# A change to a kernel

A Trainium2 kernel in Tile for eight cores. Each change is traced through the code before it is run; then its result is given, and at the end why.

## The inputs

From the reference program:

~~~python
kernel_name = 'mk_seq_postln_d1_jaxref_r4_a0f94d'
_drawn_inputs = setup_float32
def setup_float32(seed: int=0):
    np.random.seed(seed)
    _w = jnp.asarray
    def _L0_attn_setup():
        import math
        import jax, jax.numpy as jnp
        import numpy as np
        D = 256
        NH = 16
        DH = D // NH
        def _rope(q, k, base=10000.0):
            half = q.shape[-1] // 2
            freqs = jnp.arange(half, dtype=q.dtype) / half
            theta = 1.0 / base ** freqs
            t = jnp.arange(q.shape[-2], dtype=q.dtype)
            ang = t[:, None] * theta[None, :]
            cos = jnp.cos(ang)[None, None, :, :]
            sin = jnp.sin(ang)[None, None, :, :]
            def rot(x):
                x1, x2 = (x[..., :half], x[..., half:])
                return jnp.concatenate([x1 * cos - x2 * sin, x1 * sin + x2 * cos], axis=-1)
            return (rot(q), rot(k))
        key = jax.random.key(0)
        k1, k2, k3 = jax.random.split(key, 3)
        x = jax.random.normal(k1, (2, 512, D), dtype=jnp.float32)
        s = 1.0 / math.sqrt(D)
        W_qkv = jax.random.normal(k2, (D, 3 * D), dtype=jnp.float32) * s
        W_o = jax.random.normal(k3, (D, D), dtype=jnp.float32) * s
        return {'x': x, 'W_qkv': W_qkv, 'W_o': W_o}
    _L0_attn_in = _L0_attn_setup()
    def _L0_ffn_setup():
        import jax, jax.numpy as jnp
        import numpy as np
        IN_DIM = 256
        OUT_DIM = 256
        NUM_EXPERTS = 8
        TOP_K = 2
        key = jax.random.key(0)
        ks = jax.random.split(key, 5)
        s = 1.0 / np.sqrt(IN_DIM)
        x = jax.random.normal(ks[0], (4, 512, IN_DIM), dtype=jnp.float32)
        Wg = jax.random.uniform(ks[1], (IN_DIM, NUM_EXPERTS), jnp.float32, -s, s)
        bg = jnp.zeros((NUM_EXPERTS,), jnp.float32)
        We = jax.random.uniform(ks[2], (NUM_EXPERTS, OUT_DIM, IN_DIM), jnp.float32, -s, s)
        be = jax.random.uniform(ks[3], (NUM_EXPERTS, OUT_DIM), jnp.float32, -s, s)
        return {'x': x, 'Wg': Wg, 'bg': bg, 'We': We, 'be': be}
    _L0_ffn_in = _L0_ffn_setup()
    _d = {'L0_attn_x': _L0_attn_in['x'], 'L0_attn_W_qkv': _L0_attn_in['W_qkv'], 'L0_attn_W_o': _L0_attn_in['W_o'], 'L0_ffn_Wg': _L0_ffn_in['Wg'], 'L0_ffn_bg': _L0_ffn_in['bg'], 'L0_ffn_We': _L0_ffn_in['We'], 'L0_ffn_be': _L0_ffn_in['be']}
    _x0 = _d['L0_attn_x']
    _d['L0_attn_x'] = jax.random.normal(jax.random.fold_in(jax.random.key(0), 1), (16, 1024, 256), dtype=_x0.dtype)
    del _x0
    return _d
def setup_float32(seed=0):
    import zlib
    import numpy as np
    out = dict(_drawn_inputs(seed))
    spreads = {'L0_ffn_bg': (0.0, 0.1)}
    factors = {}
    for name, (base, spread) in spreads.items():
        noise = np.random.default_rng([zlib.crc32(name.encode()), seed]).standard_normal(out[name].shape)
        drawn = base * np.exp(spread * noise) if base else spread * noise
        out[name] = jnp.asarray(drawn.astype(out[name].dtype))
    for name, factor in factors.items():
        out[name] = (out[name] * factor).astype(out[name].dtype)
    return out
def setup_inputs():
    return {k: jnp.asarray(v).astype(jnp.bfloat16) for k, v in setup_float32(0).items()}
~~~

## The kernel

This version passes the check below.

~~~python
import numpy as np
import ml_dtypes
import concourse.bass as bass
import concourse.tile as tile
from concourse import mybir
from concourse.mybir import ActivationFunctionType as AF
from concourse.mybir import AluOpType as ALU
BF = mybir.dt.bfloat16
F32 = mybir.dt.float32
NB, T, D, NH, NE = 2, 1024, 256, 16, 8
NT = T // 128
ET = mybir.EngineType
ORDERED = {ET.PE, ET.DVE, ET.Activation, ET.Pool}
def input_shard_spec():
    return {"L0_attn_x": (("core_a", "core_b", "hbm"), None, None)}
def _const_table():
    p = np.arange(128)
    d = p % 16
    theta = 1.0 / (10000.0 ** ((d % 8) / 8.0))
    ang = np.arange(T)[None, :] * theta[:, None]
    cos = np.cos(ang)
    sin = np.where(d < 8, -1.0, 1.0)[:, None] * np.sin(ang)
    ident = np.eye(128)
    ix = np.zeros((128, 2, 136))
    ix[:, 0, 0:128] = ident
    ix[:, 1, 8:136] = ident
    small = np.concatenate([ident, ix.reshape(128, -1)], axis=1)
    even = ((p // 16) % 2 == 0).astype(np.float64)
    msk = np.stack([even, 1.0 - even], axis=1)
    return (
        np.concatenate([small, msk], axis=1).astype(ml_dtypes.bfloat16),
        np.concatenate([cos, sin], axis=1).astype(ml_dtypes.bfloat16),
    )
def kernel(tc, ins, outs):
    nc = tc.nc
    x_in, wqkv_in, wo_in = ins["L0_attn_x"], ins["L0_attn_W_qkv"], ins["L0_attn_W_o"]
    wg_in, bg_in, we_in, be_in = ins["L0_ffn_Wg"], ins["L0_ffn_bg"], ins["L0_ffn_We"], ins["L0_ffn_be"]
    out = outs[0]
    small_np, cs_np = _const_table()
    small_d = nc.inline_tensor(small_np, name="small_consts")
    cs_d = nc.inline_tensor(cs_np, name="rope_consts")
    PSUM = bass.MemoryType.PSUM
    with (
        tc.tile_pool(name="const", bufs=1) as cp,
        tc.tile_pool(name="work", bufs=3) as wp,
        tc.tile_pool(name="probs", bufs=22) as pp,
        tc.tile_pool(name="dram", bufs=1, space=bass.MemoryType.DRAM) as dp,
        tc.tile_pool(name="ps_s", bufs=3, space=PSUM) as ps_s,
        tc.tile_pool(name="ps_m", bufs=2, space=PSUM) as ps_m,
    ):
        wq = cp.tile([128, 2, 768], BF, name="wqkv")
        wsw = cp.tile([128, 2, 512], BF, name="wsw")
        sm = cp.tile([128, 128 + 272 + 2], BF, name="sm")
        cs = cp.tile([128, 2, T], BF, name="cs")
        wox = cp.tile([128, 2, 264], BF, name="wox")
        wo = cp.tile([128, 2, 256], BF, name="wo")
        wg = cp.tile([128, 2, NE], BF, name="wg")
        be = cp.tile([NE, D], BF, name="be")
        bgr = cp.tile([1, NE], BF, name="bgr")
        weT = cp.tile([128, 2, NE, D], BF, name="weT")
        xv = [x_in[b].rearrange("(t p) d -> p t d", p=128) for b in range(NB)]
        xs = {}
        for b, c in ((0, 0), (0, 1), (0, 2), (0, 3), (1, 0), (1, 1), (1, 2), (1, 3)):
            if c % 2 == 0:
                xt = pp.tile([128, 2, 2, D], BF, tag="p", name="x")
            xs[b, c] = xt[:, c % 2]
        we_nat = [pp.tile([128, 2, 2, D], BF, tag="p", name="we") for _ in range(4)]
        nc.sync.dma_start(out=xs[0, 0], in_=xv[0][:, 0:2, :])
        nc.scalar.dma_start(out=wq[:], in_=wqkv_in[:, :].rearrange("(k p) o -> p k o", p=128))
        nc.sync.dma_start(out=sm[:], in_=small_d[:, :])
        nc.scalar.dma_start(out=cs[:], in_=cs_d[:, :].rearrange("p (c t) -> p c t", c=2))
        for c in range(1, 4):
            nc.sync.dma_start(out=xs[0, c], in_=xv[0][:, 2 * c : 2 * c + 2, :])
        nc.sync.dma_start(out=wo[:], in_=wo_in[:, :].rearrange("(k p) o -> p k o", p=128))
        nc.sync.dma_start(out=wg[:], in_=wg_in[:, :].rearrange("(k p) e -> p k e", p=128))
        nc.sync.dma_start(out=be[:], in_=be_in[:, :])
        nc.sync.dma_start(out=bgr[:], in_=bg_in[:].unsqueeze(0))
        wev = we_in[:, :, :].rearrange("e (c p) i -> p e c i", p=128)
        for i in range(4):
            nc.sync.dma_start(out=we_nat[i][:], in_=wev[:, 2 * i : 2 * i + 2, :, :])
        for c in range(4):
            nc.sync.dma_start(out=xs[1, c], in_=xv[1][:, 2 * c : 2 * c + 2, :])
        ident = sm[:, 0:128]
        ix = sm[:, 128:400].rearrange("p (k o) -> p k o", k=2)
        mskb = sm[:, 400:402]
        msk = cp.tile([128, 2], F32, name="msk")
        neg1 = cp.tile([128, 128], BF, name="neg1")
        warm = cp.tile([128, 1], F32, name="warm")
        mhalf = cp.tile([128, 1], F32, name="mhalf")
        gs = cp.tile([128, 2, NE], F32, name="gs")
        nc.gpsimd.memset(neg1[:], -1.0)
        nc.gpsimd.memset(mhalf[:], -0.5)
        nc.vector.memset(warm[:], 0.0)
        nc.scalar.activation(warm[:], warm[:], AF.Exp)
        xT = [cp.tile([128, 2, T], BF, name=f"xT{b}") for b in range(NB)]
        qT = [cp.tile([128, 2, T], BF, name=f"qT{b}") for b in range(NB)]
        kM = [[cp.tile([128, 2, T], BF, name=f"k{m}{b}") for m in range(2)] for b in range(NB)]
        va = [cp.tile([128, NT, NH, 17], BF, name=f"va{b}") for b in range(NB)]
        for b in range(NB):
            nc.gpsimd.memset(va[b][:, :, :, 16:17], 1.0)
        rden = cp.tile([128, NB * NT, NH], F32, name="rden")
        obuf = cp.tile([128, NB * NT, D], BF, name="obuf")
        every = cp.tile([128, 8, NB * NT, D], BF, name="every")
        wv = wq[:, :, 0:512].rearrange("p k (h s d) -> p k h s d", s=2, d=8)
        sv = wsw[:].rearrange("p k (h s d) -> p k h s d", s=2, d=8)
        for k in range(2):
            nc.vector.tensor_copy(sv[:, k, :, 0, :], wv[:, k, :, 1, :])
            nc.vector.tensor_copy(sv[:, k, :, 1, :], wv[:, k, :, 0, :])
        nc.vector.tensor_copy(msk[:], mskb)
        def flush_late():
            while late:
                ent = late.pop(0)
                if advance(ent) is None:
                    posts.remove(ent)
        def mtile(shape, dtype, name):
            if longs[0] + len(late) >= 2:
                flush_late()
            return ps_m.tile(shape, dtype, tag="m", name=name)
        def rstd(dst, mv):
            nc.vector.tensor_scalar(out=dst[:], in0=mv[:, 1:2], scalar1=1e-5, scalar2=None, op0=ALU.add)
            nc.gpsimd.tensor_tensor(out=dst[:], in0=dst[:], in1=mhalf[:], op=ALU.pow)
        def qkv(b, c):
            early = b == 0 and c == 0
            sl = slice(c * 256, (c + 1) * 256)
            tp = mtile([128, 2, 256], BF, "tp")
            for i in range(2):
                for k in range(2):
                    nc.tensor.transpose(tp[:, k, i * 128 : (i + 1) * 128], xs[b, c][:, i, k * 128 : (k + 1) * 128], ident)
            if early:
                nc.scalar.copy(xT[b][:, :, sl], tp[:])
            else:
                nc.vector.tensor_copy(xT[b][:, :, sl], tp[:])
            yield 270, 1
            for g in range(2):
                for s in range(2):
                    ps = mtile([128, 2, 256], F32, "ab")
                    col = s * 256 + g * 128
                    for v, w in ((0, wq), (1, wsw)):
                        for k in range(2):
                            nc.tensor.matmul(ps[:, v, :], lhsT=w[:, k, col : col + 128], rhs=xT[b][:, k, sl], start=k == 0, stop=k == 1)
                    tt = wp.tile([128, 2, 256], BF, tag="rt", name="rt", bufs=3)
                    nc.vector.tensor_tensor(out=tt[:], in0=ps[:], in1=cs[:, :, sl], op=ALU.mult)
                    if s == 0:
                        nc.vector.tensor_tensor(out=qT[b][:, g, sl], in0=tt[:, 0, :], in1=tt[:, 1, :], op=ALU.add)
                    else:
                        kr = wp.tile([128, 256], BF, tag="kr", name="kr", bufs=3)
                        nc.vector.tensor_tensor(out=kr[:], in0=tt[:, 0, :], in1=tt[:, 1, :], op=ALU.add)
                        for m in range(2):
                            nc.vector.tensor_scalar(out=kM[b][m][:, g, sl], in0=kr[:], scalar1=msk[:, m : m + 1], scalar2=None, op0=ALU.mult)
                    yield 530, 0
            ps = mtile([128, 2, 256], F32, "vp")
            for i in range(2):
                t = 2 * c + i
                for k in range(2):
                    nc.tensor.matmul(ps[:, i, :], lhsT=xT[b][:, k, t * 128 : (t + 1) * 128], rhs=wq[:, k, 512:768], start=k == 0, stop=k == 1)
            nc.vector.tensor_copy(va[b][:, 2 * c : 2 * c + 2, :, 0:16], ps[:].rearrange("p i (h d) -> p i h d", d=16))
            yield 530, 0
        def prep():
            for e in range(NE):
                tp = mtile([128, 2, 256], BF, "wt")
                for oc in range(2):
                    for k in range(2):
                        nc.tensor.transpose(tp[:, k, oc * 128 : (oc + 1) * 128], we_nat[e // 2][:, e % 2, oc, k * 128 : (k + 1) * 128], ident)
                nc.vector.tensor_copy(weT[:, :, e, :], tp[:])
                yield 270, 0
        def prep_gate():
            woT = wp.tile([128, 2, 256], BF, name="woT", bufs=1)
            tp = mtile([128, 2, 256], BF, "wt")
            for oc in range(2):
                for k in range(2):
                    nc.tensor.transpose(tp[:, oc, k * 128 : (k + 1) * 128], wo[:, k, oc * 128 : (oc + 1) * 128], ident)
            nc.vector.tensor_copy(woT[:], tp[:])
            nc.vector.tensor_copy(wox[:, :, 0:128], wo[:, :, 0:128])
            nc.vector.tensor_copy(wox[:, :, 136:264], wo[:, :, 128:256])
            nc.vector.tensor_copy(ix[:, 0, 128:136], wg[:, 0, :])
            nc.vector.tensor_copy(ix[:, 1, 0:8], wg[:, 1, :])
            yield 270, 1
            ps = mtile([128, 2, 2, NE], F32, "gp")
            for k in range(2):
                for oc in range(2):
                    nc.tensor.matmul(ps[:, 0, k, :], lhsT=woT[:, oc, k * 128 : (k + 1) * 128], rhs=wg[:, oc, :], start=oc == 0, stop=oc == 1)
            nc.vector.tensor_copy(wox[:, :, 128:136], ps[:, 0])
            yield 110, 0
            ps = mtile([128, 2, NE], F32, "gp2")
            for k in range(2):
                nc.tensor.matmul(ps[:, 0, :], lhsT=neg1[:], rhs=wg[:, k, :], start=k == 0, stop=k == 1)
            nc.tensor.matmul(ps[:, 1, :], lhsT=neg1[0:1, :], rhs=bgr[0:1, :], start=True, stop=True)
            nc.vector.tensor_copy(gs[:], ps[:])
            yield 80, 0
        def pv_work(b, t, P):
            while longs[0]:
                yield 0, 1
            pv = mtile([128, NH, 17], F32, "pv")
            longs[0] += 1
            for hi, h in enumerate([0, 1, 2, 3, 8, 9, 10, 11, 4, 5, 6, 7, 12, 13, 14, 15]):
                g, j, par = h // 8, (h % 8) // 2, h % 2
                for kb in range(t + 1):
                    nc.tensor.matmul(pv[:, h, :], lhsT=P[kb][j // 2][:, j % 2, g * 2 + par, :], rhs=va[b][:, kb, h, :], start=kb == 0, stop=kb == t)
                if hi < NH - 1:
                    yield 18 * (t + 1), 0
            bt = b * NT + t
            nc.vector.reciprocal(rden[:, bt, :], pv[:, :, 16])
            ybf = wp.tile([128, NH, 16], BF, name="ybf")
            nc.vector.tensor_tensor(out=ybf[:], in0=pv[:, :, 0:16], in1=rden[:, bt, :].unsqueeze(2).to_broadcast([128, NH, 16]), op=ALU.mult)
            longs[0] -= 1
            posts.append([post_work(b, t, ybf), unit[0] + 1])
            yield 18 * (t + 1), 0
        def post_work(b, t, ybf):
            bt = b * NT + t
            yf = ybf[:].rearrange("p h d -> p (h d)")
            tp = mtile([128, 2, 128], BF, "yt")
            for k in range(2):
                nc.tensor.transpose(tp[:, k, :], yf[:, k * 128 : (k + 1) * 128], ident)
            yT = wp.tile([128, 2, 128], BF, name="yT")
            nc.vector.tensor_copy(yT[:], tp[:])
            yield 140, 1
            r = mtile([128, 264], F32, "r")
            tsl = slice(t * 128, (t + 1) * 128)
            for k in range(2):
                nc.tensor.matmul(r[:, k * 128 : k * 128 + 136], lhsT=xT[b][:, k, tsl], rhs=ix[:, k, :], start=k == 0, stop=False, skip_group_check=True)
            for k in range(2):
                nc.tensor.matmul(r[:], lhsT=yT[:, k, :], rhs=wox[:, k, :], start=False, stop=k == 1, skip_group_check=True)
            st = wp.tile([128, 2, 6], F32, name="st")
            mv = wp.tile([128, 2], F32, name="mv")
            rs = wp.tile([128, 1], F32, name="rs")
            nc.vector.bn_stats(st[:, 0, :], r[:, 0:128])
            nc.vector.bn_stats(st[:, 1, :], r[:, 136:264])
            nc.vector.bn_aggr(mv[:], st[:])
            rstd(rs, mv)
            lg = wp.tile([128, NE], F32, name="lg")
            nc.vector.scalar_tensor_tensor(out=lg[:], in0=gs[:, 0, :], scalar=mv[:, 0:1], in1=r[:, 128:136], op0=ALU.mult, op1=ALU.add)
            yield 420, -1
            x1 = wp.tile([128, 256], BF, name="x1")
            nc.vector.tensor_scalar(out=x1[:, 0:128], in0=r[:, 0:128], scalar1=mv[:, 0:1], scalar2=rs[:], op0=ALU.subtract, op1=ALU.mult)
            nc.vector.tensor_scalar(out=x1[:, 128:256], in0=r[:, 136:264], scalar1=mv[:, 0:1], scalar2=rs[:], op0=ALU.subtract, op1=ALU.mult)
            nc.vector.scalar_tensor_tensor(out=lg[:], in0=lg[:], scalar=rs[:], in1=gs[:, 1, :], op0=ALU.mult, op1=ALU.subtract)
            m8 = wp.tile([128, 8], F32, name="m8")
            nc.vector.max(m8[:], lg[:])
            nm = wp.tile([128, 1], F32, name="nm")
            nc.vector.tensor_scalar(out=nm[:], in0=m8[:, 0:1], scalar1=-1.0, scalar2=None, op0=ALU.mult)
            ge = wp.tile([128, NE], F32, name="ge")
            nc.scalar.activation(ge[:], lg[:], AF.Exp, bias=nm[:], scale=1.0)
            yield 0, 1
            gsum = wp.tile([128, 1], F32, name="gsum")
            gw = wp.tile([128, NE], F32, name="gw")
            nc.vector.scalar_tensor_tensor(out=gw[:], in0=lg[:], scalar=m8[:, 1:2], in1=ge[:], op0=ALU.is_ge, op1=ALU.mult, accum_out=gsum[:])
            nc.vector.reciprocal(gsum[:], gsum[:])
            gb = wp.tile([128, NE], BF, name="gb")
            nc.vector.tensor_scalar(out=gb[:], in0=gw[:], scalar1=gsum[:], scalar2=None, op0=ALU.mult)
            yield 0, 1
            x1p = mtile([128, 3, 128], BF, "x1p")
            for k in range(2):
                nc.tensor.transpose(x1p[:, k, :], x1[:, k * 128 : (k + 1) * 128], ident)
            nc.tensor.transpose(x1p[0:NE, 2, :], gb[:], ident)
            gT = wp.tile([NE, 128], BF, name="gT")
            nc.vector.tensor_copy(gT[:], x1p[0:NE, 2, :])
            x1T = wp.tile([128, 2, 128], BF, name="x1T")
            nc.vector.tensor_copy(x1T[:], x1p[:, 0:2, :])
            gd = dp.tile([NE, 128], BF, name=f"gd{bt}", tag=f"gd{bt}")
            nc.sync.dma_start(out=gd[:], in_=gT[:])
            G = wp.tile([128, NE, 128], BF, name="G")
            nc.sync.dma_start(out=G[:], in_=gd[:].unsqueeze(0).to_broadcast([128, NE, 128]))
            yield 210, 4
            xg = wp.tile([128, 2, NE, 128], BF, name="xg", bufs=2)
            nc.vector.tensor_tensor(
                out=xg[:],
                in0=x1T[:].unsqueeze(2).to_broadcast([128, 2, NE, 128]),
                in1=G[:].unsqueeze(1).to_broadcast([128, 2, NE, 128]),
                op=ALU.mult,
            )
            yield 0, 1
            finish_gen(prep_box[0])
            while longs[0]:
                yield 0, 1
            yp = mtile([128, 256], F32, "yp")
            longs[0] += 1
            nc.tensor.matmul(yp[:], lhsT=gT[:], rhs=be[:], start=True, stop=False, skip_group_check=True)
            for k in range(2):
                nc.tensor.matmul(yp[:, k * 128 : (k + 1) * 128], lhsT=x1T[:, k, :], rhs=ident, start=False, stop=False, skip_group_check=True)
            for e in range(NE):
                for k in range(2):
                    nc.tensor.matmul(yp[:], lhsT=xg[:, k, e, :], rhs=weT[:, k, e, :], start=False, stop=e == NE - 1 and k == 1, skip_group_check=True)
                if e % 2 == 1 and e < NE - 1:
                    yield 530, 0
            st2 = wp.tile([128, 6], F32, name="st2")
            mv2 = wp.tile([128, 2], F32, name="mv2")
            rs2 = wp.tile([128, 1], F32, name="rs2")
            nc.vector.bn_stats(st2[:], yp[:])
            nc.vector.bn_aggr(mv2[:], st2[:])
            rstd(rs2, mv2)
            longs[0] -= 1
            yield 530, -1
            nc.vector.tensor_scalar(out=obuf[:, bt, :], in0=yp[:], scalar1=mv2[:, 0:1], scalar2=rs2[:], op0=ALU.subtract, op1=ALU.mult)
            done_tile(bt)
            yield 0, 0
        groups = [(0, 2), (2, 4), (4, 6), (6, 8), (8, 10), (10, 12), (12, 14), (14, 15), (15, 16)]
        cc_box = []
        prep_box = []
        stores = []
        ov = out[:, :, :].rearrange("(r b) (t p) d -> p r b t d", b=NB, p=128)
        def flush_stores():
            while stores:
                lo, hi = stores.pop(0)
                for t in range(lo, hi):
                    nc.sync.dma_start(out=ov[:, :, lo // NT, t % NT, :], in_=every[:, :, t, :])
        def done_tile(bt):
            for i, (lo, hi) in enumerate(groups):
                if hi - 1 == bt:
                    cc = cc_box[0]
                    inc = cc.remote_dma_broadcast_einops(every[:, :, lo:hi, :], obuf[:, lo:hi, :], remote_sem=cc.sems[i], repeat="R p t f -> S p R t f")
                    cc.wait_inc(cc.sems[i], inc, acquire=[every[:, :, lo:hi, :]])
                    flush_stores()
                    stores.append((lo, hi))
        units = [(b, t, kb) for b in range(NB) for t in range(NT) for kb in [t] + list(range(t))]
        unit = [0]
        pvq = []
        posts = []
        chores = []
        late = []
        longs = [0]
        def advance(ent):
            try:
                cost, away = next(ent[0])
            except StopIteration:
                return None
            if away > 0:
                ent[1] = unit[0] + away
            return cost, away
        def step(budget):
            spent = 0
            for ent in list(posts[:4]):
                if spent >= budget:
                    break
                while ent[1] <= unit[0] and spent < budget:
                    res = advance(ent)
                    if res is None:
                        posts.remove(ent)
                        break
                    spent += res[0]
                    if res[1] < 0:
                        late.append(ent)
                        break
            pvs = 0
            while pvq and pvq[0][1] <= unit[0] and pvs < 700 and spent < budget:
                res = advance(pvq[0])
                if res is None:
                    pvq.pop(0)
                else:
                    pvs += res[0]
                    spent += res[0]
            while chores and spent < budget:
                ent = chores[0]
                if ent[1] > unit[0]:
                    if len(chores) < 2 or chores[1][1] > unit[0]:
                        break
                    ent = chores[1]
                res = advance(ent)
                if res is None:
                    chores.remove(ent)
                else:
                    spent += res[0]
            flush_late()
            return spent
        def finish_gen(gen):
            for _ in gen:
                pass
        with tc.collective(replica_groups=[list(range(8))], shared_outs=[every[:]], sems=len(groups)) as cc, tc.manual_schedule(engines=ORDERED):
            cc_box.append(cc)
            chunks = {(b, c): qkv(b, c) for b in range(NB) for c in range(4)}
            finish_gen(chunks[(0, 0)])
            gate = prep_gate()
            prep_box.append(prep())
            chores.extend([[g, 0] for g in [gate, chunks[(0, 1)], chunks[(0, 2)], chunks[(0, 3)], prep_box[0], chunks[(1, 0)], chunks[(1, 1)], chunks[(1, 2)], chunks[(1, 3)]]])
            Ps = {}
            for u, (b, t, kb) in enumerate(units):
                unit[0] = u
                if u == 2:
                    finish_gen(gate)
                if kb == t and t % 2 == 0:
                    finish_gen(chunks[(b, t // 2)])
                st = [ps_s.tile([128, 2, 4, 128], F32, tag="s", name="s") for _ in range(2)]
                for gi in range(4):
                    g, par = gi // 2, gi % 2
                    for j in range(4):
                        rows = slice(32 * j, 32 * j + 32)
                        nc.tensor.matmul(
                            st[j // 2][:, j % 2, gi, :],
                            lhsT=kM[b][par][rows, g, kb * 128 : (kb + 1) * 128],
                            rhs=qT[b][rows, g, t * 128 : (t + 1) * 128],
                            start=True,
                            stop=True,
                        )
                P = []
                for p in range(2):
                    pt = pp.tile([128, 2, 4, 128], BF, tag="p", name="p")
                    nc.scalar.activation(pt[:], st[p][:], AF.Exp, scale=0.25)
                    if kb == t:
                        nc.gpsimd.affine_select(out=pt[:], in_=pt[:], pattern=[[0, 8], [1, 128]], compare_op=ALU.is_ge, fill=0.0, base=0, channel_multiplier=-1)
                    P.append(pt)
                Ps.setdefault((b, t), {})[kb] = P
                if (kb == t - 1) or t == 0:
                    pvq.append([pv_work(b, t, Ps.pop((b, t))), u + (2 if t else 3)])
                step(1300)
            while posts or pvq or chores:
                unit[0] += 1
                step(1e9)
            flush_stores()
~~~

## The check

Each version is built for the chip and then run in the instruction-level simulator with its race detector on. The run must end, and the outputs must be finite and agree with the reference within bounds. A version can fail by a data race, a semaphore race, a deadlock, NaN or inf, wrong values, a read of memory that it has not written, or a refusal by the build. The simulator fills memory that was never written with NaN and refuses most reads of bytes that still belong to an earlier tile. Tile gives a tile its slot at its first write; tiles of one tag take their slots in the order in which the code first writes them, while other ready work may be reordered; a deadlock over slots is found when the kernel is built.

## Change 1, to the kernel above

~~~diff
--- before.py
+++ after.py
@@ -43,7 +43,7 @@
     with (
         tc.tile_pool(name="const", bufs=1) as cp,
         tc.tile_pool(name="work", bufs=3) as wp,
-        tc.tile_pool(name="probs", bufs=22) as pp,
+        tc.tile_pool(name="probs", bufs=32) as pp,
         tc.tile_pool(name="dram", bufs=1, space=bass.MemoryType.DRAM) as dp,
         tc.tile_pool(name="ps_s", bufs=3, space=PSUM) as ps_s,
         tc.tile_pool(name="ps_m", bufs=2, space=PSUM) as ps_m,
@@ -100,27 +100,21 @@
             nc.gpsimd.memset(va[b][:, :, :, 16:17], 1.0)
         rden = cp.tile([128, NB * NT, NH], F32, name="rden")
         obuf = cp.tile([128, NB * NT, D], BF, name="obuf")
-        every = cp.tile([128, 8, NB * NT, D], BF, name="every")
+        every = dp.tile([8, NB * NT, 128, D], BF, name="every")
         wv = wq[:, :, 0:512].rearrange("p k (h s d) -> p k h s d", s=2, d=8)
         sv = wsw[:].rearrange("p k (h s d) -> p k h s d", s=2, d=8)
         for k in range(2):
             nc.vector.tensor_copy(sv[:, k, :, 0, :], wv[:, k, :, 1, :])
             nc.vector.tensor_copy(sv[:, k, :, 1, :], wv[:, k, :, 0, :])
         nc.vector.tensor_copy(msk[:], mskb)
-        def flush_late():
-            while late:
-                ent = late.pop(0)
-                if advance(ent) is None:
-                    posts.remove(ent)
         def mtile(shape, dtype, name):
-            if longs[0] + len(late) >= 2:
-                flush_late()
             return ps_m.tile(shape, dtype, tag="m", name=name)
         def rstd(dst, mv):
             nc.vector.tensor_scalar(out=dst[:], in0=mv[:, 1:2], scalar1=1e-5, scalar2=None, op0=ALU.add)
             nc.gpsimd.tensor_tensor(out=dst[:], in0=dst[:], in1=mhalf[:], op=ALU.pow)
         def qkv(b, c):
             early = b == 0 and c == 0
+            addeng = nc.vector if early else nc.gpsimd
             sl = slice(c * 256, (c + 1) * 256)
             tp = mtile([128, 2, 256], BF, "tp")
             for i in range(2):
@@ -141,10 +135,10 @@
                     tt = wp.tile([128, 2, 256], BF, tag="rt", name="rt", bufs=3)
                     nc.vector.tensor_tensor(out=tt[:], in0=ps[:], in1=cs[:, :, sl], op=ALU.mult)
                     if s == 0:
-                        nc.vector.tensor_tensor(out=qT[b][:, g, sl], in0=tt[:, 0, :], in1=tt[:, 1, :], op=ALU.add)
+                        addeng.tensor_tensor(out=qT[b][:, g, sl], in0=tt[:, 0, :], in1=tt[:, 1, :], op=ALU.add)
                     else:
                         kr = wp.tile([128, 256], BF, tag="kr", name="kr", bufs=3)
-                        nc.vector.tensor_tensor(out=kr[:], in0=tt[:, 0, :], in1=tt[:, 1, :], op=ALU.add)
+                        addeng.tensor_tensor(out=kr[:], in0=tt[:, 0, :], in1=tt[:, 1, :], op=ALU.add)
                         for m in range(2):
                             nc.vector.tensor_scalar(out=kM[b][m][:, g, sl], in0=kr[:], scalar1=msk[:, m : m + 1], scalar2=None, op0=ALU.mult)
                     yield 530, 0
@@ -203,7 +197,7 @@
             ybf = wp.tile([128, NH, 16], BF, name="ybf")
             nc.vector.tensor_tensor(out=ybf[:], in0=pv[:, :, 0:16], in1=rden[:, bt, :].unsqueeze(2).to_broadcast([128, NH, 16]), op=ALU.mult)
             longs[0] -= 1
-            posts.append([post_work(b, t, ybf), unit[0] + 1])
+            posts.append([post_work(b, t, ybf), unit[0] + 1, False])
             yield 18 * (t + 1), 0
         def post_work(b, t, ybf):
             bt = b * NT + t
@@ -220,31 +214,43 @@
                 nc.tensor.matmul(r[:, k * 128 : k * 128 + 136], lhsT=xT[b][:, k, tsl], rhs=ix[:, k, :], start=k == 0, stop=False, skip_group_check=True)
             for k in range(2):
                 nc.tensor.matmul(r[:], lhsT=yT[:, k, :], rhs=wox[:, k, :], start=False, stop=k == 1, skip_group_check=True)
+            rb = wp.tile([128, 264], F32, name="rb")
+            nc.vector.tensor_copy(rb[:, 0:128], r[:, 0:128])
+            nc.vector.tensor_copy(rb[:, 128:264], r[:, 128:264])
+            yield 420, 0
             st = wp.tile([128, 2, 6], F32, name="st")
             mv = wp.tile([128, 2], F32, name="mv")
             rs = wp.tile([128, 1], F32, name="rs")
-            nc.vector.bn_stats(st[:, 0, :], r[:, 0:128])
-            nc.vector.bn_stats(st[:, 1, :], r[:, 136:264])
+            nc.vector.bn_stats(st[:, 0, :], rb[:, 0:128])
+            nc.vector.bn_stats(st[:, 1, :], rb[:, 136:264])
+            yield 0, 0
             nc.vector.bn_aggr(mv[:], st[:])
+            yield 0, 0
             rstd(rs, mv)
+            yield 0, 0
             lg = wp.tile([128, NE], F32, name="lg")
-            nc.vector.scalar_tensor_tensor(out=lg[:], in0=gs[:, 0, :], scalar=mv[:, 0:1], in1=r[:, 128:136], op0=ALU.mult, op1=ALU.add)
-            yield 420, -1
+            nc.vector.scalar_tensor_tensor(out=lg[:], in0=gs[:, 0, :], scalar=mv[:, 0:1], in1=rb[:, 128:136], op0=ALU.mult, op1=ALU.add)
+            yield 0, 1
             x1 = wp.tile([128, 256], BF, name="x1")
-            nc.vector.tensor_scalar(out=x1[:, 0:128], in0=r[:, 0:128], scalar1=mv[:, 0:1], scalar2=rs[:], op0=ALU.subtract, op1=ALU.mult)
-            nc.vector.tensor_scalar(out=x1[:, 128:256], in0=r[:, 136:264], scalar1=mv[:, 0:1], scalar2=rs[:], op0=ALU.subtract, op1=ALU.mult)
             nc.vector.scalar_tensor_tensor(out=lg[:], in0=lg[:], scalar=rs[:], in1=gs[:, 1, :], op0=ALU.mult, op1=ALU.subtract)
+            nc.vector.tensor_scalar(out=x1[:, 0:128], in0=rb[:, 0:128], scalar1=mv[:, 0:1], scalar2=rs[:], op0=ALU.subtract, op1=ALU.mult)
+            yield 0, 0
             m8 = wp.tile([128, 8], F32, name="m8")
             nc.vector.max(m8[:], lg[:])
+            nc.vector.tensor_scalar(out=x1[:, 128:256], in0=rb[:, 136:264], scalar1=mv[:, 0:1], scalar2=rs[:], op0=ALU.subtract, op1=ALU.mult)
+            yield 0, 0
             nm = wp.tile([128, 1], F32, name="nm")
             nc.vector.tensor_scalar(out=nm[:], in0=m8[:, 0:1], scalar1=-1.0, scalar2=None, op0=ALU.mult)
+            yield 0, 0
             ge = wp.tile([128, NE], F32, name="ge")
             nc.scalar.activation(ge[:], lg[:], AF.Exp, bias=nm[:], scale=1.0)
             yield 0, 1
             gsum = wp.tile([128, 1], F32, name="gsum")
             gw = wp.tile([128, NE], F32, name="gw")
             nc.vector.scalar_tensor_tensor(out=gw[:], in0=lg[:], scalar=m8[:, 1:2], in1=ge[:], op0=ALU.is_ge, op1=ALU.mult, accum_out=gsum[:])
+            yield 0, 0
             nc.vector.reciprocal(gsum[:], gsum[:])
+            yield 0, 0
             gb = wp.tile([128, NE], BF, name="gb")
             nc.vector.tensor_scalar(out=gb[:], in0=gw[:], scalar1=gsum[:], scalar2=None, op0=ALU.mult)
             yield 0, 1
@@ -261,13 +267,17 @@
             G = wp.tile([128, NE, 128], BF, name="G")
             nc.sync.dma_start(out=G[:], in_=gd[:].unsqueeze(0).to_broadcast([128, NE, 128]))
             yield 210, 4
-            xg = wp.tile([128, 2, NE, 128], BF, name="xg", bufs=2)
-            nc.vector.tensor_tensor(
-                out=xg[:],
-                in0=x1T[:].unsqueeze(2).to_broadcast([128, 2, NE, 128]),
-                in1=G[:].unsqueeze(1).to_broadcast([128, 2, NE, 128]),
-                op=ALU.mult,
-            )
+            xg = wp.tile([128, NE, 2, 128], BF, name="xg", bufs=2)
+            def scale(i):
+                nc.vector.tensor_tensor(
+                    out=xg[:, 2 * i : 2 * i + 2],
+                    in0=x1T[:].unsqueeze(1).to_broadcast([128, 2, 2, 128]),
+                    in1=G[:, 2 * i : 2 * i + 2, :].unsqueeze(2).to_broadcast([128, 2, 2, 128]),
+                    op=ALU.mult,
+                )
+            scale(0)
+            yield 0, 0
+            scale(1)
             yield 0, 1
             finish_gen(prep_box[0])
             while longs[0]:
@@ -279,44 +289,50 @@
                 nc.tensor.matmul(yp[:, k * 128 : (k + 1) * 128], lhsT=x1T[:, k, :], rhs=ident, start=False, stop=False, skip_group_check=True)
             for e in range(NE):
                 for k in range(2):
-                    nc.tensor.matmul(yp[:], lhsT=xg[:, k, e, :], rhs=weT[:, k, e, :], start=False, stop=e == NE - 1 and k == 1, skip_group_check=True)
+                    nc.tensor.matmul(yp[:], lhsT=xg[:, e, k, :], rhs=weT[:, k, e, :], start=False, stop=e == NE - 1 and k == 1, skip_group_check=True)
                 if e % 2 == 1 and e < NE - 1:
+                    if e < 5:
+                        scale(e // 2 + 2)
                     yield 530, 0
+            ac = wp.tile([128, 256], F32, name="ac")
+            nc.vector.tensor_copy(ac[:], yp[:])
+            longs[0] -= 1
+            yield 530, 0
             st2 = wp.tile([128, 6], F32, name="st2")
             mv2 = wp.tile([128, 2], F32, name="mv2")
             rs2 = wp.tile([128, 1], F32, name="rs2")
-            nc.vector.bn_stats(st2[:], yp[:])
+            nc.vector.bn_stats(st2[:], ac[:])
+            yield 0, 0
             nc.vector.bn_aggr(mv2[:], st2[:])
+            yield 0, 0
             rstd(rs2, mv2)
-            longs[0] -= 1
-            yield 530, -1
-            nc.vector.tensor_scalar(out=obuf[:, bt, :], in0=yp[:], scalar1=mv2[:, 0:1], scalar2=rs2[:], op0=ALU.subtract, op1=ALU.mult)
+            yield 0, 1
+            nc.vector.tensor_scalar(out=obuf[:, bt, :], in0=ac[:], scalar1=mv2[:, 0:1], scalar2=rs2[:], op0=ALU.subtract, op1=ALU.mult)
             done_tile(bt)
             yield 0, 0
         groups = [(0, 2), (2, 4), (4, 6), (6, 8), (8, 10), (10, 12), (12, 14), (14, 15), (15, 16)]
         cc_box = []
         prep_box = []
         stores = []
-        ov = out[:, :, :].rearrange("(r b) (t p) d -> p r b t d", b=NB, p=128)
+        ov = out[:, :, :].rearrange("(r b) (t p) d -> r (b t) p d", b=NB, p=128)
         def flush_stores():
             while stores:
                 lo, hi = stores.pop(0)
-                for t in range(lo, hi):
-                    nc.sync.dma_start(out=ov[:, :, lo // NT, t % NT, :], in_=every[:, :, t, :])
+                nc.sync.dma_start(out=ov[:, lo:hi], in_=every[:, lo:hi])
         def done_tile(bt):
             for i, (lo, hi) in enumerate(groups):
                 if hi - 1 == bt:
                     cc = cc_box[0]
-                    inc = cc.remote_dma_broadcast_einops(every[:, :, lo:hi, :], obuf[:, lo:hi, :], remote_sem=cc.sems[i], repeat="R p t f -> S p R t f")
-                    cc.wait_inc(cc.sems[i], inc, acquire=[every[:, :, lo:hi, :]])
+                    inc = cc.remote_dma_broadcast_einops(every[:, lo:hi], obuf[:, lo:hi, :], remote_sem=cc.sems[i], repeat="R p t f -> S R t p f")
+                    cc.wait_inc(cc.sems[i], inc, acquire=[every[:, lo:hi]])
                     flush_stores()
                     stores.append((lo, hi))
         units = [(b, t, kb) for b in range(NB) for t in range(NT) for kb in [t] + list(range(t))]
         unit = [0]
         pvq = []
+        selects = []
         posts = []
         chores = []
-        late = []
         longs = [0]
         def advance(ent):
             try:
@@ -328,38 +344,41 @@
             return cost, away
         def step(budget):
             spent = 0
-            for ent in list(posts[:4]):
-                if spent >= budget:
-                    break
-                while ent[1] <= unit[0] and spent < budget:
-                    res = advance(ent)
+            pvs = 0
+            moved = True
+            while moved:
+                moved = False
+                for ent in list(posts[:4]):
+                    if ent[1] <= unit[0]:
+                        if spent >= budget and ent[2]:
+                            continue
+                        res = advance(ent)
+                        moved = True
+                        if res is None:
+                            posts.remove(ent)
+                        else:
+                            spent += res[0]
+                for _ in range(4):
+                    if not (pvq and pvq[0][1] <= unit[0] and pvs < 700 and spent < budget):
+                        break
+                    res = advance(pvq[0])
+                    moved = True
                     if res is None:
-                        posts.remove(ent)
-                        break
-                    spent += res[0]
-                    if res[1] < 0:
-                        late.append(ent)
-                        break
-            pvs = 0
-            while pvq and pvq[0][1] <= unit[0] and pvs < 700 and spent < budget:
-                res = advance(pvq[0])
-                if res is None:
-                    pvq.pop(0)
-                else:
-                    pvs += res[0]
-                    spent += res[0]
-            while chores and spent < budget:
-                ent = chores[0]
-                if ent[1] > unit[0]:
-                    if len(chores) < 2 or chores[1][1] > unit[0]:
-                        break
-                    ent = chores[1]
-                res = advance(ent)
-                if res is None:
-                    chores.remove(ent)
-                else:
-                    spent += res[0]
-            flush_late()
+                        pvq.pop(0)
+                    else:
+                        pvs += res[0]
+                        spent += res[0]
+                if chores and spent < budget:
+                    ent = chores[0]
+                    if ent[1] > unit[0] and len(chores) > 1:
+                        ent = chores[1]
+                    if ent[1] <= unit[0]:
+                        res = advance(ent)
+                        moved = True
+                        if res is None:
+                            chores.remove(ent)
+                        else:
+                            spent += res[0]
             return spent
         def finish_gen(gen):
             for _ in gen:
@@ -395,12 +414,16 @@
                     pt = pp.tile([128, 2, 4, 128], BF, tag="p", name="p")
                     nc.scalar.activation(pt[:], st[p][:], AF.Exp, scale=0.25)
                     if kb == t:
-                        nc.gpsimd.affine_select(out=pt[:], in_=pt[:], pattern=[[0, 8], [1, 128]], compare_op=ALU.is_ge, fill=0.0, base=0, channel_multiplier=-1)
+                        selects.append(pt)
                     P.append(pt)
                 Ps.setdefault((b, t), {})[kb] = P
                 if (kb == t - 1) or t == 0:
                     pvq.append([pv_work(b, t, Ps.pop((b, t))), u + (2 if t else 3)])
                 step(1300)
+                for _ in range(2 if t < 2 else 1):
+                    if selects:
+                        pt = selects.pop(0)
+                        nc.gpsimd.affine_select(out=pt[:], in_=pt[:], pattern=[[0, 8], [1, 128]], compare_op=ALU.is_ge, fill=0.0, base=0, channel_multiplier=-1)
             while posts or pvq or chores:
                 unit[0] += 1
                 step(1e9)
~~~

### Trace

1. The hunks, in order.
 - `probs` goes from 22 to 32 slots of 2 KiB.
 - `every` moves from SBUF (64 KiB per partition) to a DRAM tile `[8, 16, 128, 256]`.
 - `flush_late` and the guard in `mtile` go; PSUM tag `m` keeps 2 slots.
 - The rope adds move to `nc.gpsimd` except in chunk (0,0).
 - Each entry of `posts` gets a third field, `False`.
 - `post_work` copies `r` to `rb` and `yp` to `ac`, both in `wp`, and gains many `yield 0, 0`.
 - `xg` becomes `[128, NE, 2, 128]`, filled by four calls of `scale(i)`, two of them inside the yp loop.
 - The broadcast string, `ov` and the store change shape.
 - `step` becomes round-robin.
 - `affine_select` is deferred through `selects`.

2. Space: `probs` adds 20 KiB, `rb` 3 x 1056 B and `ac` 3 x 1024 B, while 64 KiB leaves SBUF. Growth is negative.

3. `every`: `"R p t f -> S R t p f"` gives the dims of `every[:, lo:hi]`. `ov` merges (b t): the step of b is 1024*256 and that of t is 128*256, and 8 t make one b, so the merge is regular. The store is [8, hi-lo, 128, 256] on both sides. `acquire=[every[:, lo:hi]]` still precedes the store, which comes one group later or at the end. Whether the broadcast helper takes a DRAM destination is not visible; the Trainium skill on hangs does speak of remote DMAs into HBM.

4. Rope adds: `tt`, `qT` and `kr` are SBUF bf16. The Trainium skill bars GpSimd from PSUM, and `ps` is read by `nc.vector` alone. Legal.

5. `selects`: can a P be read unmasked? For t = 0 and t = 1 both tiles are popped in the diagonal unit. For t >= 2 one is popped at u and one at u+1, while the pv entry is ready only at u+t+2. The select is earlier in program order, so the dependency holds.

6. PSUM tag `m`: does the removed guard leave three tiles live? `r` is now copied out before its yield, as are `tp`, `yt` and `x1p`. `pv` and `yp` each hold `longs[0]` until their last read. One long and one short tile fit 2 slots.

7. `step`: `ent[2]` is always False, so `if spent >= budget and ent[2]` never skips. Up to four posts always advance, one yield per round, until a positive `away`. With U the unit in which a pv ends, a post runs: U+1 `yT`; U+2 `r`, `rb`, `lg`; U+3 `x1`, `ge`; U+4 `gb`; U+5 `gT`, `x1T`, `G` and `yield 210, 4`; U+9 `scale(0)`, `scale(1)`; U+10 yp with `scale(2)`, `scale(3)`, if `longs[0]` is 0. `x1T` has 3 slots and is read until the end of yp. Can four be live?

8. First trips. pv(0,0) ends at unit 3; pv(0,1) at 5, sharing the budget with chores; pv(0,2) at 9; pv(0,3) at 13. The `x1T` writes fall at 8, 10, 14 and 18. Post 0 reaches its yp check at 13, finds pv(0,3) open, and runs at 14. Three tiles are live at 14, and post 0 and post 1 have ended yp by 15. `xg` has two live. This closes.

9. Middle of batch 0: pv(0,4) to pv(0,6) end near 17, 24 and 31, wide apart. At most two posts hold `x1T`. This closes too.

10. The batch boundary. Units of (0,7) are 28 to 35, so its pv is ready at 37. Each advance costs 144 and `pvs < 700` allows 5 per unit: 5, 5, 5 in 37 to 39 and the last in 40, so U = 40. pv(1,0), queued at 36, is ready at 39; its 16 advances of 18 also fit in unit 40 (144 + 288 = 432), so U = 40. pv(1,1) is ready at 40, gets 8 advances there and ends in 41. pv(1,2) is ready at 43 (units 39 to 41): 13 advances of 54 in 43, 3 in 44, so U = 44. Chores are exhausted by then: four chunks of 2920 remain near unit 10 and at least about 530 goes per unit.

11. Numbering these posts 7, 8, 9 and 10: post 6 meets the open pv(1,1) at 41, runs yp in 42 and leaves in 43, so `posts[:4]` holds 7 to 10. `x1T` is written by 7 and 8 at 45, by 9 at 46, and by 10 at 44+5 = 49. Post 7 reaches its scales at 45+4 = 49 and yp at 50.

12. Unit 49, round 1, emits on VectorE: post 7 `scale(0)`, post 8 `scale(0)`, then post 10 `tensor_copy(gT...)` and `tensor_copy(x1T[:], ...)`. Round 2 emits post 7 `scale(1)`; unit 50 emits its `scale(2)` and `scale(3)`. So the fourth `x1T` is first written while those of 7, 8 and 9 are unreleased.

13. Is that wait merely a stall? The passing code, traced the same way, also has post 10 at its `x1p` stage in the unit before post 7's yp. There its whole `xg` multiply comes before the copies on VectorE; only TensorE's yp matmuls remain as readers of post 7's tiles, and they use the other `m` slot while `x1p` sits in the first. VectorE stalls and resumes. So four live tiles are not fatal in themselves.

14. After the change post 7's `x1T` is still to be read by `scale(1)`, `scale(2)` and `scale(3)` on VectorE, behind the copy that waits for its slot. `ORDERED` contains `ET.DVE`, so `tc.manual_schedule(engines=ORDERED)` keeps the emitted order, and the Trainium skill calls the VectorE queue strict FIFO. The copy waits for reads that stand behind it. The `gT` copy just before closes a second ring: it waits for post 7's `be` matmul on TensorE, which is emitted in unit 50.

15. Would a shift of one unit escape it? If post 10 came at 50, round 1 would emit post 7's first yp part and `scale(2)`, then post 10's copy, with `scale(3)` still in round 2. The ring stays. Only a slip of two units would avoid it, and pv(1,2) shows no such delay: unit 43 spends 420 on post 9 and about 702 on pv, under 1300.

16. Other places: `rb` and `lg` have three live at 43 (posts 7, 8, 9), which fits. `xg` has two live at 49. `ac` lives from yp to the next unit, and posts 7 and 8 run yp in 50 one after the other if reached.

17. Weighing: values, masks, PSUM and stores close. The slot cycle on `x1T` (3 slots, fourth write in unit 49, readers `scale(1)` to `scale(3)` behind it on the same ordered engine) follows from program order alone and is met when slots are assigned. The forecast is a deadlock reported by the build.

Verdict before the run: it deadlocks (chance of passing: 7 in 100).

### Result

The version deadlocked.

~~~text
concourse.bass_interp.DeadlockException: Deadlock detected!
Tile x1T_3374 (needed by I-3375, InstTensorCopy from kernel.py::264) is waiting for a slot of tag 'x1T' (without tag= or offset=, a tile's tag is its name) of pool 'work' (bufs=3); all of that tag's slots are held by x1T_3131, x1T_3143, x1T_3188.
Tile G_3378 (needed by I-3379, InstDMACopy from kernel.py::268) is waiting for a slot of tag 'G' (without tag= or offset=, a tile's tag is its name) of pool 'work' (bufs=3); all of that tag's slots are held by G_3135, G_3147, G_3192.
If the tiles on a line above must be live at the same time, raise bufs= for their tag or give some of them another tag.
Core 0, ins I-3380, InstTensorTensor from kernel.py::272 deadlocked waiting for instruction I-3375, InstTensorCopy from kernel.py::264 to start in instruction I-3380
Core 0, ins I-3381, InstTensorTensor from kernel.py::272 deadlocked waiting for instruction I-3380, InstTensorTensor from kernel.py::272 to start in instruction I-3381
Core 0, ins I-3412, InstTensorTensor from kernel.py::272 deadlocked waiting for instruction I-3381, InstTensorTensor from kernel.py::272 to start in instruction I-3412
Core 0, ins I-3415, InstMatmult from kernel.py::292 deadlocked waiting for instruction I-3380, InstTensorTensor from kernel.py::272 to complete in instruction I-3415
Core 0, ins I-3416, InstMatmult from kernel.py::292 deadlocked waiting for instruction I-3380, InstTensorTensor from kernel.py::272 to complete in instruction I-3416
Core 0, ins I-3416, InstMatmult from kernel.py::292 deadlocked waiting for instruction I-3415, InstMatmult from kernel.py::292 to start in instruction I-3416
Core 0, ins I-3417, InstMatmult from kernel.py::292 deadlocked waiting for instruction I-3416, InstMatmult from kernel.py::292 to start in instruction I-3417
Core 0, ins I-3418, InstMatmult from kernel.py::292 deadlocked wai
~~~

## Trying a fix

Steps 12 and 14 hold. Copy I-3375 needs x1T_3374 while x1T_3131, x1T_3143 and x1T_3188 fill the tag; I-3380 and I-3381 stand behind it. G_3378 and `gT` need four slots too. In unit 50 `xg` meets the same ring, with three live.

~~~diff
--- before.py
+++ after.py
@@ -259,14 +259,14 @@
                 nc.tensor.transpose(x1p[:, k, :], x1[:, k * 128 : (k + 1) * 128], ident)
             nc.tensor.transpose(x1p[0:NE, 2, :], gb[:], ident)
-            gT = wp.tile([NE, 128], BF, name="gT")
+            gT = wp.tile([NE, 128], BF, name="gT", bufs=4)
             nc.vector.tensor_copy(gT[:], x1p[0:NE, 2, :])
-            x1T = wp.tile([128, 2, 128], BF, name="x1T")
+            x1T = wp.tile([128, 2, 128], BF, name="x1T", bufs=4)
             nc.vector.tensor_copy(x1T[:], x1p[:, 0:2, :])
             gd = dp.tile([NE, 128], BF, name=f"gd{bt}", tag=f"gd{bt}")
             nc.sync.dma_start(out=gd[:], in_=gT[:])
-            G = wp.tile([128, NE, 128], BF, name="G")
+            G = wp.tile([128, NE, 128], BF, name="G", bufs=4)
             nc.sync.dma_start(out=G[:], in_=gd[:].unsqueeze(0).to_broadcast([128, NE, 128]))
             yield 210, 4
-            xg = wp.tile([128, NE, 2, 128], BF, name="xg", bufs=2)
+            xg = wp.tile([128, NE, 2, 128], BF, name="xg", bufs=4)
             def scale(i):
                 nc.vector.tensor_tensor(
~~~

`posts[:4]` lets at most four posts be in progress, so four slots bound all four tags, including `xg` in unit 50, where post 9's `scale(0)` precedes post 7's `scale(3)`. The patch adds 11008 bytes per partition, under the roughly 38 KiB that the change freed. Later units keep the other tags within three. The remaining risk is the broadcast into DRAM and its stores, which the deadlock hid; passing is likely. Chance of passing: 85 in 100.

The patched version passed the check.

The patched version passed and was not run on a chip. It cures the fault for the check and gives up only space. "`G_3378` and `gT` need four slots too" is false: both would merely stall. SP is not in `ORDERED`, and post 7's `be` matmul, which frees `gT`, waits for nothing behind the copy. So "Steps 12 and 14 hold" is too wide: step 14's second ring is false. No run tested the `xg` raise alone.

## Why change 1 failed

`tc.manual_schedule(engines=ORDERED)` includes `ET.DVE`, so VectorE keeps the emitted order: a first write that waits for a slot must not stand ahead of the VectorE reads that free it. The rule comes from the code and the message. Before the change the whole `xg` multiply was one instruction before yp, so an `x1T` copy that waited had only TensorE reads to wait for.

On a chip. The build stops while the instructions are being ordered, so no program exists and nothing reaches a chip.

The trace in hindsight. Steps 11, 12 and the first ring of step 14 decided it. The message confirms three held `x1T` and a copy ahead of the old scales on an ordered VectorE.

Step 14's second ring, over `gT`, is false: the `be` matmul on TensorE waits for nothing behind that copy, so the copy only stalls, and the message's slot lines name `x1T` and `G` but not `gT`. `G`, which the step does not mention, waits as a victim: the scales that would free its slots stand behind the `x1T` copy.

Step 7 is wrong that `x1T` is read until the end of yp: its last reader is `scale(3)`, emitted after e = 3. Step 8 is wrong that pv(0,0) ends at unit 3: chores of 530 leave it 12 of its 16 advances there, so by the printed budget it ends in unit 4; the step's finding stands.

Step 16 stops at unit 49 for `xg`. By the same counts post 9's `scale(0)` in unit 50 opens a third `xg` between post 7's `scale(2)` and `scale(3)`, with 2 slots: another ring, which the patched version's 4 slots cover. Step 16 is also wrong that posts 7 and 8 both run yp in unit 50: post 7 holds `longs[0]` when post 8 looks in round 1, and `yield 0, 1` puts post 8 off to unit 51. The unit numbers in steps 8 to 12 are hand counts that the message does not print, so 49 is unconfirmed. Step 3 rested on an unseen helper; the patched version passes with `every` in DRAM, which settles that doubt for the check.

To carry over. When a change splits a tile's reads or writes across yields and interleaves several generators on an engine whose order is kept, find what the oldest instance's release still needs from that engine: its last read there or, as for `xg`, a write there that a reader on another engine waits for. Count how many instances can reach the tile's first write before that is emitted, and compare the count with the tag's `bufs`.
